# A change to a kernel

A Trainium2 kernel in Tile. Each change is traced through the code before it is run; then its result is given, and at the end why.

## The inputs

From the reference program:

~~~python
kernel_name = 'mk_perceiver_d2_seqx_r4_ae4c87'
~~~

The reference program's inputs, by name, type and shape:

~~~text
x: float32 [32, 64, 256]
ctx_1024: float32 [32, 256, 256]
mask_1x1xSxS2_ik1: int32 [1, 1, 64, 256]
L0_xattn_ln1_g: float32 [256]
L0_xattn_ln1_b: float32 [256]
L0_xattn_ln2_g: float32 [256]
L0_xattn_ln2_b: float32 [256]
L0_xattn_Wq: float32 [256, 1024]
L0_xattn_Wkv: float32 [256, 2048]
L0_xattn_Wo: float32 [1024, 256]
L0_attn_Wq: float32 [256, 256]
L0_attn_bq: float32 [256]
L0_attn_Wk: float32 [256, 256]
L0_attn_bk: float32 [256]
L0_attn_Wv: float32 [256, 256]
L0_attn_bv: float32 [256]
L0_attn_gamma: float32 [256]
L0_attn_beta: float32 [256]
L0_ffn_w_gate: int32 [768, 256]
L0_ffn_w_up: int32 [768, 256]
L0_ffn_w_down: int32 [256, 768]
L1_xattn_Wq: float32 [256, 256]
L1_xattn_bq: float32 [256]
L1_xattn_Wk: float32 [256, 256]
L1_xattn_bk: float32 [256]
L1_xattn_Wv: float32 [256, 256]
L1_xattn_bv: float32 [256]
L1_xattn_Wo: float32 [256, 256]
L1_xattn_bo: float32 [256]
L1_attn_ln_w: float32 [256]
L1_attn_ln_b: float32 [256]
L1_attn_Wi: float32 [64, 256]
L1_attn_bi: float32 [64]
L1_attn_Wf: float32 [64, 256]
L1_attn_bf: float32 [64]
L1_attn_Wz: float32 [64, 256]
L1_attn_bz: float32 [64]
L1_attn_Wo: float32 [64, 256]
L1_attn_bo: float32 [64]
L1_attn_Wp: float32 [256, 64]
L1_attn_bp: float32 [256]
L1_ffn_Wr: float32 [256, 8]
L1_ffn_br: float32 [8]
L1_ffn_W1: float32 [8, 256, 1024]
L1_ffn_b1: float32 [8, 1024]
L1_ffn_W2: float32 [8, 1024, 256]
L1_ffn_b2: float32 [8, 256]
~~~

## The kernel

This version passes the check below. Parts that the changes do not touch are left out, as marked.

~~~python
from contextlib import ExitStack
import concourse.bass as bass
import concourse.tile as tile
from concourse import mybir
from concourse.masks import make_identity
from concourse._compat import with_exitstack
F32 = mybir.dt.float32
I32 = mybir.dt.int32
AF = mybir.ActivationFunctionType
ALU = mybir.AluOpType
AX = mybir.AxisListType
P = 128
B, S, D = 32, 64, 256
S2 = 256
NT = B * S
NTILE = NT // P
KD = D // P
EPS = 1e-5
PP = {}
for _n, _w in (
    ("ln1_g", 2), ("ln1_b", 2), ("ln2_g", 2), ("ln2_b", 2), ("a_bq", 2), ("x_bq", 2), ("x_bk", 2),
    ("s_lnw", 2), ("s_lnb", 2), ("s_bi", 1), ("s_bf", 1), ("s_bz", 1), ("s_bo", 1), ("b1", 64),
):
    PP[_n] = (sum(w for _, w in PP.values()), _w)
NPP = sum(w for _, w in PP.values())
ROWS = {}
for _n, _w in (
    ("a_bk", 256), ("a_bv", 256), ("gamma", 256), ("beta", 256), ("x_bv", 256), ("x_bo", 256), ("s_bp", 256), ("br", 8),
# ... lines 29 to 34 stand in the diff
    const = ctx.enter_context(tc.tile_pool(name="const", bufs=1))
    small = ctx.enter_context(tc.tile_pool(name="small", bufs=2))
    psum_scope = ctx.enter_context(ExitStack())
    psum_now = [None]
    n_bufs = {}
    def ps(tag, shape, name):
        return psum_now[0].tile(shape, F32, tag=tag, bufs=n_bufs[tag], name=name)
    def ps_mm(shape, name):
        return ps("mm", shape, name)
    def ps_s(shape, name):
        return ps("s", shape, name)
    def ps_pt(shape, name):
        return ps("pt", shape, name)
    def ps_o(shape, name):
        return ps("o", shape, name)
    turn = [0]
    def evac(o, i):
        turn[0] += 1
        if turn[0] % 2:
            nc.scalar.copy(o, i)
        else:
            nc.vector.tensor_copy(o, i)
# ... lines 57 to 68 stand in the diff
    def row(name):
        at, w = ROWS[name]
        return rows[:, at : at + w]
    ident = const.tile([P, P], F32, tag="ident", name="ident")
    make_identity(nc, ident)
    headind = const.tile([P, 8], F32, tag="headind", name="headind")
    bd = const.tile([P, P], F32, tag="bd", name="bd")
    for t_, pat in ((headind, [[-16, 8]]), (bd, [[-16, 8], [0, 16]])):
        nc.gpsimd.memset(t_, 1.0)
        nc.gpsimd.affine_select(
            out=t_, in_=t_, compare_op=ALU.is_ge, fill=0.0, base=0, pattern=pat, channel_multiplier=1
        )
        neg = [[-s_, n_] for s_, n_ in pat]
        nc.gpsimd.affine_select(
            out=t_, in_=t_, compare_op=ALU.is_ge, fill=0.0, base=15, pattern=neg, channel_multiplier=-1
        )
    hm = const.tile([P, 2], F32, tag="hm", name="hm")
    nc.vector.tensor_reduce(hm, headind.rearrange("p (j i) -> p i j", i=2), AX.X, ALU.add)
# ... lines 87 to 93 stand in the diff
        for i, s_ in enumerate(srcs):
# ... lines 95 to 101 stand in the diff
        nc.vector.tensor_tensor(t_, r, r, ALU.mult)
        nc.vector.tensor_tensor(t_, t_, ve, ALU.mult)
        nc.vector.tensor_scalar(t_, t_, -0.5, 1.5, ALU.mult, ALU.add)
        nc.vector.tensor_tensor(r, r, t_, ALU.mult)
        return mv, r
    def ln_apply(o, src, mv, r, i):
        nc.vector.tensor_scalar(o, src, mv[:, i, 0:1], r[:, i : i + 1], ALU.subtract, ALU.mult)
    def transposed(dst, srcs, name, g=None, b=None):
        n = len(srcs)
        for kd in range(KD):
            pst = ps_pt([P, n * P], f"tr_{name}_{kd}")
            for i, s_ in enumerate(srcs):
                nc.tensor.transpose(pst[:, i * P : (i + 1) * P], s_[:, kd * P : (kd + 1) * P], ident)
            if g is None:
                evac(dst[:, kd, :], pst)
            else:
                nc.vector.tensor_scalar(dst[:, kd, :], pst, ppv(g, kd), ppv(b, kd), ALU.mult, ALU.add)
    def load(name, shape, src, pool, eng=None, dt=F32):
        t_ = pool.tile(shape, dt, tag=name, name=name)
        (eng or nc.sync).dma_start(out=t_, in_=src)
# ... lines 122 to 150 stand in the diff
                r_ = gb[:, k].rearrange("p k f -> p (k f)").unsqueeze(1).to_broadcast([P, width, D])
                nc.gpsimd.tensor_tensor(ap, ap, r_, op)
        wkT = w.tile([P, 8, D], F32, tag="wkT", name="wkT")
        for j2 in range(4):
            pst = ps_pt([P, 4, P], f"wkTp{j2}")
# ... lines 156 to 203 stand in the diff
                    nc.sync.dma_start(
# ... lines 205 to 294 stand in the diff
    lw = ctx.enter_context(tc.tile_pool(name="lw", bufs=1))
    mw = ctx.enter_context(tc.tile_pool(name="mw", bufs=2))
    f_w = {}
    for name, c, n_ in (("f_wg", KD, 768), ("f_wu", KD, 768), ("f_wd", 6, D)):
        f_w[name] = lw.tile([P, c, n_], F32, tag=name, name=name)
    x_wq, x_wk, x_wv = (
        load(n, [P, 2, D], d[n].rearrange("(k p) n -> p k n", p=P), lw) for n in ("x_wq", "x_wk", "x_wv")
    )
    x_wo = lw.tile([P, 2, D], F32, tag="x_wo", name="x_wo")
    for h in range(16):
        c_, j_, i_ = h // 8, h % 8 // 2, h % 2
        nc.sync.dma_start(
            out=x_wo[32 * j_ + 16 * i_ : 32 * j_ + 16 * i_ + 16, c_, :],
            in_=d["x_wo"][P * i_ + 16 * (h // 2) : P * i_ + 16 * (h // 2) + 16, :],
        )
    s_w = load("s_w", [P, KD, D], d["s_w"].rearrange("(k p) n -> p k n", p=P), lw)
    s_wp = load("s_wp", [P, D], d["s_wp"], lw)
    m_wr = load("m_wr", [P, KD, 8], d["m_wr"].rearrange("(k p) n -> p k n", p=P), lw)
    def load_expert(e):
        w1 = mw.tile([P, KD, 1024], F32, tag="w1", name=f"w1_{e}")
        nc.sync.dma_start(out=w1, in_=d["m_w1"][e].rearrange("(k p) n -> p k n", p=P))
        w2 = mw.tile([P, 8, D], F32, tag="w2", name=f"w2_{e}")
        nc.sync.dma_start(out=w2, in_=d["m_w2"][e].rearrange("(k p) n -> p k n", p=P))
        return w1, w2
    def normed(pool, g, name):
        src = x[4 * g : 4 * g + 4]
        mv, r = ln_stats(src, f"{name}{g}")
        xn = []
        for i in range(4):
            n_ = pool.tile([P, D], F32, tag=f"xn{i}", name=f"xn_{name}{g}_{i}")
            ln_apply(n_, src[i], mv, r, i)
            xn.append(n_)
        return xn
    with ExitStack() as s2:
        p1 = s2.enter_context(tc.tile_pool(name="s2p1", bufs=1))
        p2 = s2.enter_context(tc.tile_pool(name="s2p2", bufs=2))
        p3 = s2.enter_context(tc.tile_pool(name="s2p3", bufs=3))
        for name in ("f_wg", "f_wu", "f_wd"):
            dst = f_w[name]
            raw = load(f"{name}_i", [P, dst.shape[1], dst.shape[2]],
                       d[name].rearrange("(k p) n -> p k n", p=P), p1, nc.gpsimd, I32)
            for k in range(dst.shape[1]):
                nc.vector.tensor_scalar(dst[:, k, :], raw[:, k, :], 1.0 / 127.0, None, ALU.mult)
        for g in range(4):
            xn = normed(p2, g, "la")
            xT = p2.tile([P, KD, 512], F32, tag="xT", name=f"xT_la{g}")
            transposed(xT, xn, f"la{g}")
            qT = p2.tile([P, KD, 512], F32, tag="qT", name=f"qT{g}")
            for c in range(2):
                pq = ps_mm([P, 512], f"laq{g}_{c}")
                for kd in range(KD):
                    nc.tensor.matmul(
                        pq, a_wq[:, kd, c * P : (c + 1) * P], xT[:, kd, :], start=(kd == 0), stop=(kd == KD - 1)
                    )
                nc.scalar.activation(qT[:, c, :], pq, AF.Relu, bias=ppv("a_bq", c))
            ys = []
            for t in range(4):
                nm = f"{g}_{t}"
                tk = slice(t * P, (t + 1) * P)
                pkv = ps_mm([P, 512], f"lakv{nm}")
                for kd in range(KD):
                    nc.tensor.matmul(pkv, xT[:, kd, tk], a_wkv[:, kd, :], start=(kd == 0), stop=(kd == KD - 1))
                k_ = p3.tile([P, D], F32, tag="lak", name=f"lak{nm}")
                nc.vector.tensor_tensor(k_, pkv[:, 0:D], row("a_bk"), ALU.add)
                nc.scalar.activation(k_, k_, AF.Relu)
                v_ = p3.tile([P, 2, P + 1], F32, tag="lav", name=f"lav{nm}")
# ... lines 361 to 367 left out
                pc = ps_o([P, 2, P + 8], f"lac{nm}")
                for i in range(2):
                    r_ = slice(64 * i, 64 * i + 64)
                    pk = ps_s([P, 2, P + 1], f"lakvs{nm}_{i}")
# ... lines 372 to 375 left out
                    kvb = p3.tile([P, 2, P + 8], F32, tag="kvb", name=f"kvb{nm}_{i}")
                    nc.vector.tensor_tensor(
                        kvb[:, :, 0:P], pk[:, :, 0:P], bd.unsqueeze(1).to_broadcast([P, 2, P]), ALU.mult
                    )
                    nc.vector.tensor_tensor(
                        kvb[:, :, P : P + 8],
                        pk[:, :, P : P + 1].to_broadcast([P, 2, 8]),
                        headind.unsqueeze(1).to_broadcast([P, 2, 8]),
# ... lines 384 to 393 left out
                den = p3.tile([P, 2, 8], F32, tag="laden", name=f"laden{nm}")
                nc.vector.tensor_scalar(den, pc[:, :, P : P + 8], 1e-6, None, ALU.max)
                nc.vector.reciprocal(den, den)
                y = p2.tile([P, D], F32, tag=f"y{t}", name=f"y{nm}")
                for c in range(2):
                    nc.vector.tensor_tensor(
                        y[:, c * P : (c + 1) * P].rearrange("p (h e) -> p h e", h=8),
                        pc[:, c, 0:P].rearrange("p (h e) -> p h e", h=8),
                        den[:, c, :].unsqueeze(2).to_broadcast([P, 8, 16]),
# ... lines 403 to 405 left out
                ys.append(y)
            mv, r = ln_stats(ys, f"lay{g}")
            for t in range(4):
                y = ys[t]
                ln_apply(y, y, mv, r, t)
# ... lines 411 to 413 left out
        for g in range(4):
# ... lines 415 to 418 left out
            for f in range(6):
                pg = ps_mm([P, 512], f"ffg{g}_{f}")
                pu = ps_s([P, 512], f"ffu{g}_{f}")
                for dst, wt in ((pg, f_w["f_wg"]), (pu, f_w["f_wu"])):
                    for kd in range(KD):
                        nc.tensor.matmul(
                            dst, wt[:, kd, f * P : (f + 1) * P], xT[:, kd, :], start=(kd == 0), stop=(kd == KD - 1)
                        )
                sg = p3.tile([P, 512], F32, tag="sg", name=f"sg{g}_{f}")
                nc.scalar.activation(sg, pg, AF.Silu)
                nc.vector.tensor_tensor(hT[:, f, :], pu, sg, ALU.mult)
            for t in range(4):
                pd = ps_mm([P, D], f"ffd{g}_{t}")
# ... lines 432 to 437 left out
    with ExitStack() as s4:
        p1 = s4.enter_context(tc.tile_pool(name="s4p1", bufs=1))
        p2 = s4.enter_context(tc.tile_pool(name="s4p2", bufs=2))
        p3 = s4.enter_context(tc.tile_pool(name="s4p3", bufs=3))
        psum_now[0] = s4.enter_context(tc.tile_pool(name="s4ps", bufs=1, space=bass.MemoryType.PSUM))
        n_bufs.update(mm=1, s=4, pt=2, o=1)
        mi = p1.tile([P, S2], I32, tag="mi", name="mi")
        for i in range(2):
            nc.sync.dma_start(out=mi[64 * i : 64 * i + 64, :], in_=d["mask"])
        mb = p1.tile([P, S2], F32, tag="mb", name="mb")
# ... lines 448 to 454 left out
        nc.vector.tensor_tensor(
            vd,
            row("x_bv").rearrange("p (c f) -> p c f", c=2),
            ident.unsqueeze(1).to_broadcast([P, 2, P]),
            ALU.mult,
        )
        nc.vector.tensor_reduce(vb, vd, AX.X, ALU.add)
        for g in range(4):
# ... lines 463 to 465 left out
            q = p2.tile([P, 2, 8, 2, S], F32, tag="q", name=f"xq{g}")
            for c in range(2):
                pq = ps_mm([P, 512], f"xaq{g}_{c}")
                for kd in range(KD):
                    nc.tensor.matmul(
                        pq, x_wq[:, kd, c * P : (c + 1) * P], xT[:, kd, :], start=(kd == 0), stop=(kd == KD - 1)
                    )
                for i in range(2):
                    nc.vector.tensor_scalar(
                        q[:, c, :, i, :],
                        pq.rearrange("p (b s) -> p b s", b=8),
# ... lines 477 to 481 left out
            for bp in range(4):
                t = 4 * g + bp
                cT = p2.tile([P, KD, 512], F32, tag="xcT", name=f"xcT{t}")
                nc.sync.dma_start(out=cT, in_=d["ctxT"][t])
                kT = p2.tile([P, 2, 512], F32, tag="xkT", name=f"xkT{t}")
                for c in range(2):
                    pk = ps_mm([P, 512], f"xak{t}_{c}")
                    for kd in range(KD):
                        nc.tensor.matmul(
                            pk, x_wk[:, kd, c * P : (c + 1) * P], cT[:, kd, :], start=(kd == 0), stop=(kd == KD - 1)
                        )
                    nc.scalar.activation(kT[:, c, :], pk, AF.Identity, bias=ppv("x_bk", c))
                v = p2.tile([P, 2, 2, D], F32, tag="xv", name=f"xv{t}")
                for b2 in range(2):
                    pv = ps_mm([P, 2, D], f"xav{t}_{b2}")
                    for kc in range(2):
                        c0 = b2 * S2 + kc * P
                        for kd in range(KD):
                            nc.tensor.matmul(
                                pv[:, kc, :],
                                cT[:, kd, c0 : c0 + P],
# ... lines 503 to 506 left out
                    nc.vector.tensor_copy(v[:, b2], pv)
                oT = p2.tile([P, 2, 2, S], F32, tag="xoT", name=f"xoT{t}")
                for c in range(2):
                    nm = f"{t}_{c}"
                    scs = [ps_s([P, 2, S2], f"xsc{nm}_{j}") for j in range(4)]
                    for b2 in range(2):
                        for j in range(4):
                            r_ = slice(32 * j, 32 * j + 32)
                            nc.tensor.matmul(
                                scs[j][:, b2, :],
                                q[r_, c, 2 * bp + b2].rearrange("p i s -> p (i s)"),
                                kT[r_, c, b2 * S2 : (b2 + 1) * S2],
# ... lines 519 to 522 left out
                    sm = p3.tile([P, 2, 4], F32, tag="xsm", name=f"xsm{nm}")
                    pr = p2.tile([P, 2, 4, S2], F32, tag="xpr", name=f"xpr{nm}")
                    for j in range(4):
                        for b2 in range(2):
                            ne = p3.tile([P, S2], F32, tag="xne", name=f"xne{nm}_{j}_{b2}")
                            nmax = p3.tile([P, 1], F32, tag="xnm", name=f"xnm{nm}_{j}_{b2}")
                            nc.vector.tensor_tensor_reduce(
                                ne, scs[j][:, b2, :], mb, 1.0, 3.0e38, ALU.add, ALU.min, nmax
                            )
                            nc.scalar.activation(
                                pr[:, b2, j, :], ne, AF.Exp, bias=nmax, scale=-1.0, accum_out=sm[:, b2, j : j + 1]
                            )
                    nc.vector.reciprocal(sm, sm)
                    ra = p3.tile([P, 2, 4, 32], F32, tag="xra", name=f"xra{nm}")
                    for b2 in range(2):
                        nc.vector.tensor_tensor(
                            ra[:, b2],
                            sm[:, b2].unsqueeze(2).to_broadcast([P, 4, 32]),
                            hsel.rearrange("p i e -> p (i e)").unsqueeze(1).to_broadcast([P, 4, 32]),
                            ALU.mult,
                        )
                    pR = ps_mm([P, 2, P], f"xrT{nm}")
                    for b2 in range(2):
                        nc.tensor.matmul(
                            pR[:, b2, :], ra[:, b2].rearrange("p j e -> p (j e)"), ident, start=True, stop=True
                        )
                    rT = p3.tile([P, 2, P], F32, tag="xrT", name=f"xrTs{nm}")
                    nc.scalar.copy(rT, pR)
                    po = ps_o([P, 2, P], f"xpo{nm}")
                    for b2 in range(2):
                        pTs = []
                        for kc in range(2):
                            pT_ps = ps_pt([P, 4, P], f"xpTp{nm}_{b2}_{kc}")
                            for j in range(4):
                                nc.tensor.transpose(
                                    pT_ps[:, j, :], pr[:, b2, j, kc * P : (kc + 1) * P], ident
                                )
                            pT = p3.tile([P, 4, P], F32, tag="xpT", name=f"xpT{nm}_{b2}_{kc}", bufs=4)
                            evac(pT, pT_ps)
                            pTs.append(pT)
                        for kc in range(2):
                            for j in range(4):
                                nc.tensor.matmul(
                                    po[32 * j : 32 * j + 32, b2, :],
                                    v[:, b2, kc, P * c + 32 * j : P * c + 32 * j + 32],
# ... lines 568 to 571 left out
                    om = p3.tile([P, 2, 2, S], F32, tag="xom", name=f"xom{nm}")
                    nc.vector.tensor_tensor(
                        om.rearrange("p b i s -> p b (i s)"), po, rT, ALU.mult
                    )
                    nc.vector.scalar_tensor_tensor(
                        oT[:, c], om[:, :, 0, :], vb[:, c : c + 1], om[:, :, 1, :], ALU.add, ALU.add
                    )
                nc.gpsimd.tensor_tensor(x[t], x[t], row("x_bo"), ALU.add)
                pw = ps_mm([P, D], f"xpw{t}")
                for c in range(2):
                    nc.tensor.matmul(
                        pw, oT[:, c].rearrange("p b s -> p (b s)"), x_wo[:, c, :], start=(c == 0), stop=(c == 1)
                    )
                nc.vector.tensor_tensor(x[t], pw, x[t], ALU.add)
    psum_late = ctx.enter_context(tc.tile_pool(name="psum2", bufs=1, space=bass.MemoryType.PSUM))
    psum_now[0] = psum_late
    n_bufs.update(mm=3, s=2, pt=2, o=1)
    NB = B // 2
    with ExitStack() as s5:
        p1 = s5.enter_context(tc.tile_pool(name="s5p1", bufs=1))
        p2 = s5.enter_context(tc.tile_pool(name="s5p2", bufs=2))
        xTs = []
        for g in range(4):
            xn = normed(p2, g, "sl")
            mv, r = ln_stats(xn, f"sl2_{g}")
            for i in range(4):
                ln_apply(xn[i], xn[i], mv, r, i)
            xT = p1.tile([P, KD, 512], F32, tag=f"slT{g}", name=f"slT{g}")
            transposed(xT, xn, f"sl{g}", "s_lnw", "s_lnb")
            xTs.append(xT)
        def gate_tile(name):
            return p1.tile([P, NB, S + 1], F32, tag=name, name=name)
        li, lf, m, fs, iz, c_ = (gate_tile(n) for n in ("g_li", "g_lf", "g_m", "g_fs", "g_iz", "g_c"))
        z = p1.tile([P, NB, S], F32, tag="g_z", name="g_z")
        o = p1.tile([P, NB, S], F32, tag="g_o", name="g_o")
        tmp = p1.tile([P, NB, S], F32, tag="g_tmp", name="g_tmp")
        for t_, val in ((li, 0.0), (lf, -1e30), (fs, 0.0), (iz, 0.0)):
            nc.vector.memset(t_[:, :, 0:1], val)
        for n, bias in enumerate(("s_bi", "s_bf", "s_bz", "s_bo")):
            for gg in range(2):
                pg = ps_mm([P, 512], f"slg{n}_{gg}")
# ... lines 613 to 622 left out
                bs = slice(8 * gg, 8 * gg + 8)
                if n < 2:
                    dst = (li, lf)[n][:, bs, 1:]
                    nc.vector.tensor_scalar(dst, pgv, ppv(bias), -20.0, ALU.add, ALU.max)
                    nc.vector.tensor_scalar(dst, dst, 20.0, None, ALU.min)
                else:
                    nc.scalar.activation((z, o)[n - 2][:, bs, :], pgv, (AF.Tanh, AF.Sigmoid)[n - 2], bias=ppv(bias))
# ... lines 630 to 632 left out
        nc.vector.tensor_tensor(tmp, m[:, :, 0:S], lf[:, :, 1:], ALU.add)
        nc.vector.tensor_tensor(tmp, tmp, m[:, :, 1:], ALU.subtract)
        nc.scalar.activation(fs[:, :, 1:], tmp, AF.Exp)
        tmp2 = p1.tile([P, NB, S], F32, tag="g_tmp2", name="g_tmp2")
        nc.gpsimd.tensor_tensor(tmp2, li[:, :, 1:], m[:, :, 1:], ALU.subtract)
        nc.scalar.activation(tmp2, tmp2, AF.Exp)
        nc.vector.tensor_tensor(iz[:, :, 1:], tmp2, z, ALU.mult)
        nc.vector.tensor_tensor_scan(flat(c_), flat(fs), flat(iz), 0.0, ALU.mult, ALU.add)
        hT = p1.tile([P, NB, S], F32, tag="g_h", name="g_h")
        nc.scalar.activation(hT, c_[:, :, 1:], AF.Tanh)
        nc.vector.tensor_tensor(hT, hT, o, ALU.mult)
        for t in range(NTILE):
            hh, bb = divmod(2 * t, NB)
            r_ = slice(64 * hh, 64 * hh + 64)
            nc.gpsimd.tensor_tensor(x[t], x[t], row("s_bp"), ALU.add)
            pw = ps_mm([P, D], f"slp{t}")
            nc.tensor.matmul(
                pw, hT[r_, bb : bb + 2, :].rearrange("p b s -> p (b s)"), s_wp[r_, :], start=True, stop=True
            )
            nc.vector.tensor_tensor(x[t], pw, x[t], ALU.add)
    E = 8
    CB = 3
    with ExitStack() as s6:
        p1 = s6.enter_context(tc.tile_pool(name="s6p1", bufs=1))
        p2 = s6.enter_context(tc.tile_pool(name="s6p2", bufs=2))
        p3 = s6.enter_context(tc.tile_pool(name="s6p3", bufs=3))
        dram = s6.enter_context(tc.tile_pool(name="s6d", bufs=1, space=bass.MemoryType.DRAM))
# ... lines 660 to 662 left out
        nc.scalar.dma_start(
            out=b2r.rearrange("p e d -> p (e d)"),
            in_=d["m_b2"].rearrange("e d -> (e d)").unsqueeze(0).to_broadcast([P, E * D]),
# ... lines 666 to 672 left out
        sp1 = iota("sp1", [P, NTILE], [[P, NTILE]], 1, 1)
        c8 = iota("c8", [P, E], [[-16, E]], 0, 1)
        i8 = iota("i8", [P, E], [[1, E]], 0, 0)
        rk = iota("rk", [P, NTILE, E], [[0, NTILE], [1, E]], 1, 0)
        nc.vector.reciprocal(rk, rk)
        rst = p1.tile([P, NTILE, E], F32, tag="rst", name="rst")
# ... lines 679 to 684 left out
        nc.vector.tensor_reduce(vals[:, P : P + 1], c8, AX.X, ALU.add)
# ... lines 686 to 689 left out
        before = p1.tile([P, P], F32, tag="before", name="before")
# ... lines 691 to 693 left out
        thr = iota("thr", [P, E, NTILE - CB], [[0, E], [P, NTILE - CB]], CB * P, 0)
        lg = ps_o([P, NTILE, E], "lg")
# ... lines 696 to 713 left out
        def te(name):
            return p1.tile([P, NTILE, E], F32, tag=name, name=name)
        def t1(name):
            return p1.tile([P, NTILE, 1], F32, tag=name, name=name)
        def spread(t_):
            return t_.to_broadcast([P, NTILE, E])
        def flat8(t_):
            return t_.rearrange("p t e -> p (t e)")
        xs, zs, s1_, s2_, df, pw_ = (te(n) for n in ("xs", "zs", "s1", "s2", "df", "pw"))
        mx, tau, fm, sl = (t1(n) for n in ("mx", "tau", "fm", "sl"))
        nc.vector.tensor_tensor(xs, lg, row("br").unsqueeze(1).to_broadcast([P, NTILE, E]), ALU.add)
        nc.vector.tensor_reduce(mx, xs, AX.X, ALU.max)
        nc.vector.tensor_tensor(xs, xs, spread(mx), ALU.subtract)
        nc.vector.tensor_scalar(xs, xs, 0.5, None, ALU.mult)
        for t in range(NTILE):
# ... lines 729 to 741 left out
        nc.vector.tensor_reduce(tau, df, AX.X, ALU.max)
        nc.vector.tensor_scalar(tau, tau, -2.0, None, ALU.add)
        def mass():
            nc.vector.tensor_tensor(df, xs, spread(tau), ALU.subtract)
            nc.vector.scalar_tensor_tensor(pw_, df, 0.0, df, ALU.max, ALU.mult)
            nc.vector.tensor_reduce(fm, pw_, AX.X, ALU.add)
        mass()
        nc.vector.tensor_scalar(df, df, 0.0, None, ALU.max)
        nc.vector.tensor_reduce(sl, df, AX.X, ALU.add)
        nc.vector.reciprocal(sl, sl)
# ... lines 752 to 754 left out
        nc.vector.reciprocal(fm, fm)
        nc.vector.tensor_tensor(pw_, pw_, spread(fm), ALU.mult)
        gate = p1.tile([P, E, NTILE], F32, tag="gate", name="gate")
        nc.vector.scalar_tensor_tensor(gate.rearrange("p e t -> p t e"), pw_, 1e-9, pw_, ALU.is_gt, ALU.mult)
        gT_ps = ps_pt([P, P], "gT_ps")
        nc.tensor.transpose(gT_ps, gate.rearrange("p e t -> p (e t)"), ident)
# ... lines 761 to 763 left out
        nc.scalar.copy(gT, gT_ps)
# ... lines 765 to 767 left out
        pcb = ps_s([P, 1], "pcb")
        nc.tensor.matmul(pcb, before, cnt, start=True, stop=True)
        pce = ps_s([P, E], "pce")
        nc.tensor.matmul(pce, cnt.to_broadcast([P, P]), headind, start=True, stop=True)
# ... lines 772 to 777 left out
        nc.vector.tensor_scalar(top, end, float(CB * P), None, ALU.min)
# ... lines 779 to 785 left out
        def lookup(name, nb, sel_, rows_, s_of, count):
# ... lines 787 to 803 left out
            for k in range(nb):
                nc.vector.scalar_tensor_tensor(
                    junk, rl_s[:, k, 0:P], s_of[:, k : k + 1], rg[:, k, :], ALU.is_equal, ALU.mult,
                    accum_out=gs[:, k : k + 1],
# ... lines 808 to 856 left out
        def more_front(name):
            def lt(n, shape, dt=F32):
# ... lines 859 to 878 left out
            b2 = lt("b2m", [P, D])
# ... lines 880 to 898 left out
            at = PP["b1"][0]
# ... lines 900 to 947 left out
def _laid_out(i):
    import numpy as np
    def cols(v):
        return v.reshape(-1, P).T
    def twice(v):
        return np.concatenate([v, v]).reshape(P, 1)
    ctx = i["ctx_1024"].reshape(B, S2, D)
    pp = {
# ... lines 956 to 962 left out
    rows = {
# ... lines 964 to 983 left out
def kernel(**inputs):
# ... lines 985 to 988 left out
    arrays, args = {}, {}
    for name, a in _laid_out({k: np.asarray(v) for k, v in inputs.items()}).items():
        a = np.ascontiguousarray(a)
        arrays[f"in_{name}"] = a
        args[name] = nc.dram_tensor(f"in_{name}", a.shape, mybir.dt.from_np(a.dtype), kind="ExternalInput").ap()
# ... lines 994 to 998 left out
~~~

## The check

Each version is built for the chip and then run in the instruction-level simulator with its race detector on. The run must end, and the outputs must be finite and agree with the reference within bounds. A version can fail by a data race, a semaphore race, a deadlock, NaN or inf, wrong values, a read of memory that it has not written, or a refusal by the build. The simulator fills memory that was never written with NaN and refuses most reads of bytes that still belong to an earlier tile. Tile gives a tile its slot at its first write; tiles of one tag take their slots in the order in which the code first writes them, while other ready work may be reordered; a deadlock over slots is found when the kernel is built.

## Change 1, to the kernel above

~~~diff
--- before.py
+++ after.py
@@ -29,6 +29,45 @@
 ):
     ROWS[_n] = (sum(w for _, w in ROWS.values()), _w)
 NROWS = sum(w for _, w in ROWS.values())
+class Weave:
+    def __init__(self, tc, nc, banks):
+        self.tc, self.nc, self.now, self.at = tc, nc, 0.0, {}
+        self.banks = {tag: [0.0] * n for tag, n in banks.items()}
+    def mm(self, *args, **kw):
+        self.tc.keep_in_program_order(self.nc.tensor.matmul(*args, **kw))
+    def tr(self, *args):
+        self.tc.keep_in_program_order(self.nc.tensor.transpose(*args))
+    def post(self, key, delay=0.0):
+        self.at[key] = self.now + delay
+    def run(self, lanes):
+        todo = []
+        for lane in lanes:
+            req = next(lane, None)
+            if req is not None:
+                todo.append([lane, self.now, req])
+        while todo:
+            best = None
+            for entry in todo:
+                _, last, (cost, after, banks, hold, need) = entry
+                start = max(last + after, self.now)
+                for key in need:
+                    start = max(start, self.at.get(key, float("inf")))
+                for tag, n in banks.items():
+                    start = max(start, sorted(self.banks[tag])[n - 1])
+                if best is None or start < best[0]:
+                    best = start, entry
+            start, entry = best
+            assert start < float("inf"), "every lane waits"
+            lane, _, (cost, after, banks, hold, need) = entry
+            self.now = entry[1] = start + cost
+            for tag, n in banks.items():
+                free = sorted(self.banks[tag])
+                self.banks[tag] = free[n:] + [self.now + hold] * n
+            entry[2] = next(lane, None)
+            if entry[2] is None:
+                todo.remove(entry)
+def step(cost, after=0.0, banks=None, hold=0.0, need=()):
+    return cost, after, banks or {}, hold, need
 @with_exitstack
 def kernel_body(ctx: ExitStack, tc: tile.TileContext, d: dict, out: bass.AP):
     nc = tc.nc
@@ -57,12 +96,14 @@
     x = []
     for t in range(NTILE):
         xt = const.tile([P, D], F32, tag=f"x{t}", name=f"x{t}")
-        nc.sync.dma_start(out=xt, in_=d["x"][t * P : (t + 1) * P, :])
         x.append(xt)
     pp = const.tile([P, NPP], F32, tag="pp", name="pp")
-    nc.scalar.dma_start(out=pp, in_=d["pp"])
     rows = const.tile([P, NROWS], F32, tag="rows", name="rows")
-    nc.gpsimd.dma_start(out=rows, in_=d["rows"].to_broadcast([P, NROWS]))
+    def load_x(t):
+        nc.sync.dma_start(out=x[t], in_=d["x"][t * P : (t + 1) * P, :])
+    nc.sync.dma_start(out=pp, in_=d["pp"])
+    for t in range(2):
+        load_x(t)
     def ppv(name, j=0):
         at = PP[name][0] + j
         return pp[:, at : at + 1]
@@ -87,7 +128,7 @@
     nc.vector.tensor_scalar(hm, hm, -0.25, None, ALU.mult)
     mhalf = const.tile([P, 16], F32, tag="mhalf", name="mhalf")
     nc.gpsimd.memset(mhalf, -0.5)
-    def ln_stats(srcs, name):
+    def ln_stats(srcs, name, twice=False):
         n = len(srcs)
         st = small.tile([P, n, 6], F32, tag=f"st{n}", name=f"st_{name}")
         mv = small.tile([P, n, 2], F32, tag=f"mv{n}", name=f"mv_{name}")
@@ -95,7 +136,10 @@
             nc.vector.bn_stats(st[:, i, :], s_)
             nc.vector.bn_aggr(mv[:, i, :], st[:, i, :])
         ve = small.tile([P, n], F32, tag=f"ve{n}", name=f"ve_{name}")
-        nc.vector.tensor_scalar(ve, mv[:, :, 1], EPS, None, ALU.add)
+        if twice:
+            nc.vector.tensor_scalar(ve, mv[:, :, 1], 1.0 + EPS, EPS * EPS, ALU.mult, ALU.add)
+        else:
+            nc.vector.tensor_scalar(ve, mv[:, :, 1], EPS, None, ALU.add)
         r = small.tile([P, n], F32, tag=f"r{n}", name=f"r_{name}")
         nc.gpsimd.tensor_tensor(r, ve, mhalf[:, 0:n], ALU.pow)
         t_ = small.tile([P, n], F32, tag=f"t{n}", name=f"t_{name}")
@@ -122,29 +166,31 @@
         return t_
     G = 4
     SK = S2 + S
-    a_wq = load("a_wq", [P, KD, D], d["a_wq"].rearrange("(k p) n -> p k n", p=P), const, nc.gpsimd)
-    a_wkv = load("a_wkv", [P, KD, 2 * D], d["a_wkv"].rearrange("(k p) n -> p k n", p=P), const, nc.gpsimd)
+    a_wq = const.tile([P, KD, D], F32, tag="a_wq", name="a_wq")
+    a_wkv = const.tile([P, KD, 2 * D], F32, tag="a_wkv", name="a_wkv")
     with ExitStack() as s1:
         w = s1.enter_context(tc.tile_pool(name="s1w", bufs=1))
         p2 = s1.enter_context(tc.tile_pool(name="s1p2", bufs=2))
         p3 = s1.enter_context(tc.tile_pool(name="s1p3", bufs=3))
         psum_now[0] = s1.enter_context(tc.tile_pool(name="s1ps", bufs=1, space=bass.MemoryType.PSUM))
         n_bufs.update(mm=2, s=2, pt=2, u=2)
+        wv1 = Weave(tc, nc, n_bufs)
+        mm, tr, post = wv1.mm, wv1.tr, wv1.post
         wq = w.tile([P, KD, 1024], F32, tag="wq", name="wq")
-        nc.scalar.dma_start(out=wq, in_=d["l0x_wq"].rearrange("(k p) n -> p k n", p=P))
         wk = w.tile([P, KD, 1024], F32, tag="wk", name="wk")
-        nc.scalar.dma_start(out=wk, in_=d["l0x_wkv"][:, 0:1024].rearrange("(k p) n -> p k n", p=P))
         wv = w.tile([P, KD, 1024], F32, tag="wv", name="wv")
-        nc.scalar.dma_start(out=wv, in_=d["l0x_wkv"][:, 1024:2048].rearrange("(k p) n -> p k n", p=P))
         wo = w.tile([P, 8, D], F32, tag="wo", name="wo")
-        nc.gpsimd.dma_start(out=wo, in_=d["l0x_wo"].rearrange("(k p) n -> p k n", p=P))
+        def load_w(dst, name, cols=slice(None)):
+            nc.sync.dma_start(out=dst, in_=d[name][:, cols].rearrange("(k p) n -> p k n", p=P))
+        load_w(wk, "l0x_wkv", slice(0, 1024))
+        load_w(wq, "l0x_wq")
         gb = w.tile([P, 4, KD, P], F32, tag="gb", name="gb")
         for n, name in enumerate(("ln1_g", "ln1_b", "ln2_g", "ln2_b")):
             pst = ps_pt([P, KD, P], f"gbp{n}")
             for kd in range(KD):
                 col = p2.tile([P, P], F32, tag="gbcol", name=f"gbcol{n}_{kd}")
                 nc.vector.tensor_copy(col, ppv(name, kd).to_broadcast([P, P]))
-                nc.tensor.transpose(pst[:, kd, :], col, ident)
+                tr(pst[:, kd, :], col, ident)
             evac(gb[:, n], pst)
         def affine(ap, n, width):
             for k, op in ((n, ALU.mult), (n + 1, ALU.add)):
@@ -156,48 +202,14 @@
             for jj in range(2):
                 for kd in range(KD):
                     j = 2 * j2 + jj
-                    nc.tensor.transpose(pst[:, 2 * jj + kd, :], wk[:, kd, j * P : (j + 1) * P], ident)
+                    tr(pst[:, 2 * jj + kd, :], wk[:, kd, j * P : (j + 1) * P], ident)
             evac(wkT[:, 2 * j2 : 2 * j2 + 2].rearrange("p j f -> p (j f)"), pst.rearrange("p a f -> p (a f)"))
-        for g in range(B // G):
-            mv, r = ln_stats(x[2 * g : 2 * g + 2], f"x0_{g}")
-            la = p2.tile([P, 2, D], F32, tag="la", name=f"la{g}")
-            for i in range(2):
-                ln_apply(la[:, i, :], x[2 * g + i], mv, r, i)
-            mv, r = ln_stats([la[:, i, :] for i in range(2)], f"a0_{g}")
-            for i in range(2):
-                ln_apply(la[:, i, :], la[:, i, :], mv, r, i)
-            affine(la, 2, 2)
-            ls = p2.tile([P, 2, D], F32, tag="ls", name=f"ls{g}")
-            nc.sync.dma_start(out=ls[0:64], in_=la[64:128])
-            nc.sync.dma_start(out=ls[64:128], in_=la[0:64])
-            lt = p2.tile([P, KD, G * S], F32, tag="latT", name=f"latT{g}")
-            transposed(lt, [la[:, i, :] for i in range(2)], f"lat{g}")
-            q = w.tile([P, 8, G * S], F32, tag="q", name=f"q{g}")
-            for j2 in range(4):
-                pq = ps_mm([P, 2, G * S], f"pq{g}_{j2}")
-                for jj in range(2):
-                    for kd in range(KD):
-                        nc.tensor.matmul(
-                            pq[:, jj],
-                            wq[:, kd, (2 * j2 + jj) * P : (2 * j2 + jj + 1) * P],
-                            lt[:, kd, :],
-                            start=(kd == 0),
-                            stop=(kd == KD - 1),
-                        )
-                nc.scalar.mul(q[:, 2 * j2 : 2 * j2 + 2, :], pq, 0.125)
-            qk = w.tile([P, KD, G, 8, 2, S], F32, tag="qk", name=f"qk{g}")
-            for j in range(8):
-                pqk = [ps_mm([P, KD, G * S], f"pqk{g}_{j}_{i}") for i in range(2)]
-                for kd in range(KD):
-                    for i in range(2):
-                        h_ = slice(64 * i, 64 * i + 64)
-                        nc.tensor.matmul(
-                            pqk[i][:, kd], wkT[h_, j, kd * P : (kd + 1) * P], q[h_, j, :], start=True, stop=True
-                        )
-                for i in range(2):
-                    evac(qk[:, :, :, j, i, :], pqk[i].rearrange("p k (b s) -> p k b s", b=G))
-            for bp in range(2):
-                t = 2 * g + bp
+        groups, tiles, batches = {}, {}, {}
+        T4 = 0.72
+        def context_lane():
+            for t in range(NTILE):
+                if t >= 2:
+                    yield step(0.0, 0.0, need=[("u", 2 * (t - 2) + 1)])
                 cx = p2.tile([P, 4, D], F32, tag="cx", name=f"cx{t}")
                 for b2 in range(2):
                     b = 2 * t + b2
@@ -205,90 +217,202 @@
                         out=cx[:, 2 * b2 : 2 * b2 + 2, :],
                         in_=d["ctx"][b * S2 : (b + 1) * S2, :].rearrange("(t p) d -> p t d", p=P),
                     )
+                if t == 0:
+                    load_w(wv, "l0x_wkv", slice(1024, 2048))
+                    load_w(wo, "l0x_wo")
+                if t + 2 < NTILE:
+                    load_x(t + 2)
+                if t == 2:
+                    nc.sync.dma_start(out=a_wq, in_=d["a_wq"].rearrange("(k p) n -> p k n", p=P))
+                    nc.sync.dma_start(out=a_wkv, in_=d["a_wkv"].rearrange("(k p) n -> p k n", p=P))
+                    nc.sync.dma_start(out=rows, in_=d["rows"].to_broadcast([P, NROWS]))
                 mvc, rc = ln_stats([cx[:, i, :] for i in range(4)], f"c{t}")
                 for i in range(4):
                     ln_apply(cx[:, i, :], cx[:, i, :], mvc, rc, i)
                 affine(cx, 0, 4)
-                uT = w.tile([P, KD, 8, 2, 2, S], F32, tag="uT", name=f"uT{t}")
-                for b2 in range(2):
-                    nm = f"{t}_{b2}"
-                    cT = p2.tile([P, KD, SK + S], F32, tag="cT", name=f"cT{nm}")
-                    transposed(cT[:, :, S:SK], [cx[:, 2 * b2 + i, :] for i in range(2)], f"c{nm}")
-                    b4 = 2 * bp + b2
-                    for c0 in (0, SK):
-                        nc.gpsimd.tensor_copy(cT[:, :, c0 : c0 + S], lt[:, :, b4 * S : (b4 + 1) * S])
-                    lk = [la, ls] if b2 == 0 else [ls, la]
-                    prs = [p3.tile([P, 2 * SK], F32, tag="pr", name=f"pr{nm}_{jp}", bufs=5) for jp in range(4)]
-                    pT = [[], []]
+                tiles[t] = {"cx": cx}
+                post(("cx", t), 18.0)
+        def query_lane():
+            for g in range(B // G):
+                if g >= 2:
+                    yield step(0.0, 0.0, need=[("u", G * (g - 2) + G - 1)])
+                mv, r = ln_stats(x[2 * g : 2 * g + 2], f"x0_{g}", twice=True)
+                la = p2.tile([P, 2, D], F32, tag="la", name=f"la{g}")
+                for i in range(2):
+                    ln_apply(la[:, i, :], x[2 * g + i], mv, r, i)
+                affine(la, 2, 2)
+                ls = p2.tile([P, 2, D], F32, tag="ls", name=f"ls{g}")
+                nc.sync.dma_start(out=ls[0:64], in_=la[64:128])
+                nc.sync.dma_start(out=ls[64:128], in_=la[0:64])
+                yield step(T4, 12.0, {"pt": 1}, 1.0)
+                lt = p2.tile([P, KD, G * S], F32, tag="latT", name=f"latT{g}")
+                pst = ps_pt([P, KD, G * S], f"tr_lat{g}")
+                for kd in range(KD):
+                    for i in range(2):
+                        tr(pst[:, kd, i * P : (i + 1) * P], la[:, i, kd * P : (kd + 1) * P], ident)
+                nc.scalar.copy(lt, pst)
+                groups[g] = {"la": la, "ls": ls, "lt": lt}
+                post(("lt", g), 1.0)
+                q = w.tile([P, 8, G * S], F32, tag="q", name=f"q{g}")
+                for j2 in range(4):
+                    yield step(1.8, 0.0 if j2 else 1.0, {"mm": 1}, 1.0)
+                    pq = ps_mm([P, 2, G * S], f"pq{g}_{j2}")
                     for jj in range(2):
-                        k0 = 0 if jj else S
-                        pTp = [ps_pt([P, 4, P], f"pTp{nm}_{jj}_{n}") for n in range(2)]
+                        for kd in range(KD):
+                            mm(
+                                pq[:, jj],
+                                wq[:, kd, (2 * j2 + jj) * P : (2 * j2 + jj + 1) * P],
+                                lt[:, kd, :],
+                                start=(kd == 0),
+                                stop=(kd == KD - 1),
+                            )
+                    nc.scalar.mul(q[:, 2 * j2 : 2 * j2 + 2, :], pq, 0.125)
+                if g:
+                    yield step(0.0, 0.0, need=[("sc", G * g - 1)])
+                qk = w.tile([P, KD, G, 8, 2, S], F32, tag="qk", name=f"qk{g}")
+                groups[g]["qk"] = qk
+                for n in range(8):
+                    j = 2 * (n % 4) + n // 4
+                    tag = ("mm", "s")[n % 2]
+                    yield step(0.95, 0.0 if n else 1.0, {tag: 2}, 1.0)
+                    pqk = [ps(tag, [P, KD, G * S], f"pqk{g}_{j}_{i}") for i in range(2)]
+                    for kd in range(KD):
+                        for i in range(2):
+                            h_ = slice(64 * i, 64 * i + 64)
+                            mm(pqk[i][:, kd], wkT[h_, j, kd * P : (kd + 1) * P], q[h_, j, :], start=True, stop=True)
+                    for i, copy in ((0, nc.scalar.copy), (1, nc.vector.tensor_copy)):
+                        copy(qk[:, :, :, j, i, :], pqk[i].rearrange("p k (b s) -> p k b s", b=G))
+                    post(("qk", g, j), 1.1)
+        def key_lane():
+            for b in range(B):
+                t, b2 = divmod(b, 2)
+                need = [("cx", t), ("lt", b // G)]
+                if b >= 2:
+                    need.append(("sc", b - 2))
+                yield step(T4, 0.0, {"pt": 1}, 1.0, need=need)
+                lt, b4 = groups[b // G]["lt"], b % G
+                cx = tiles[t]["cx"]
+                cT = p2.tile([P, KD, SK + S], F32, tag="cT", name=f"cT{t}_{b2}")
+                for c0 in (0, SK):
+                    nc.gpsimd.tensor_copy(cT[:, :, c0 : c0 + S], lt[:, :, b4 * S : (b4 + 1) * S])
+                pst = ps_pt([P, KD, S2], f"tr_c{t}_{b2}")
+                for kd in range(KD):
+                    for i in range(2):
+                        tr(pst[:, kd, i * P : (i + 1) * P], cx[:, 2 * b2 + i, kd * P : (kd + 1) * P], ident)
+                nc.scalar.copy(cT[:, :, S:SK], pst)
+                batches[b] = {"cT": cT}
+                post(("cT", b), 1.2)
+        def score_lane():
+            for b in range(B):
+                nm = f"{b // 2}_{b % 2}"
+                b4 = b % G
+                need = [("cT", b)]
+                if b >= 2:
+                    need.append(("T", b - 2))
+                prs = None
+                for jj in range(2):
+                    k0 = 0 if jj else S
+                    for jp in range(4):
+                        j = 2 * jp + jj
+                        yield step(1.08, 0.0, {"s": 1}, 1.9, need=need + [("qk", b // G, j)])
+                        if prs is None:
+                            cT, qk = batches[b]["cT"], groups[b // G]["qk"]
+                            prs = [
+                                p3.tile([P, 2 * SK], F32, tag="pr", name=f"pr{nm}_{i}", bufs=8) for i in range(4)
+                            ]
+                            batches[b]["prs"] = prs
+                        sc = ps_s([P, SK], f"sc{nm}_{j}")
+                        for kd in range(KD):
+                            mm(
+                                sc,
+                                qk[:, kd, b4, j].rearrange("p i s -> p (i s)"),
+                                cT[:, kd, k0 : k0 + SK],
+                                start=(kd == 0),
+                                stop=(kd == KD - 1),
+                            )
+                        nmax = p3.tile([P, 1], F32, tag="nmax", name=f"nmax{nm}_{j}", bufs=4)
+                        nc.vector.tensor_reduce(nmax, sc, AX.X, ALU.max, negate=True)
+                        sm = p3.tile([P, 1], F32, tag="sm", name=f"sm{nm}_{j}", bufs=4)
+                        pr = prs[jp][:, jj * SK : (jj + 1) * SK]
+                        nc.scalar.activation(pr, sc, AF.Exp, bias=nmax, accum_out=sm)
+                        nc.vector.reciprocal(sm, sm)
+                        nc.vector.tensor_scalar(pr, pr, sm, None, ALU.mult)
+                    post(("pr", b, jj), 3.2)
+                post(("sc", b))
+        def applied_lane():
+            for b in range(B):
+                t, b2 = divmod(b, 2)
+                nm = f"{t}_{b2}"
+                bp = t % 2
+                pT = [[], []]
+                for jj in range(2):
+                    for n in range(2):
+                        yield step(T4, 0.0, {"pt": 1}, 1.0, need=[("pr", b, jj)])
+                        prs = batches[b]["prs"]
+                        pTp = ps_pt([P, 4, P], f"pTp{nm}_{jj}_{n}")
                         for jp in range(4):
-                            j = 2 * jp + jj
-                            sc = ps_s([P, SK], f"sc{nm}_{j}")
-                            for kd in range(KD):
-                                nc.tensor.matmul(
-                                    sc,
-                                    qk[:, kd, b4, j].rearrange("p i s -> p (i s)"),
-                                    cT[:, kd, k0 : k0 + SK],
-                                    start=(kd == 0),
-                                    stop=(kd == KD - 1),
-                                )
-                            nmax = p3.tile([P, 1], F32, tag="nmax", name=f"nmax{nm}_{j}", bufs=4)
-                            nc.vector.tensor_reduce(nmax, sc, AX.X, ALU.max, negate=True)
-                            sm = p3.tile([P, 1], F32, tag="sm", name=f"sm{nm}_{j}", bufs=4)
-                            pr = prs[jp][:, jj * SK : (jj + 1) * SK]
-                            nc.scalar.activation(pr, sc, AF.Exp, bias=nmax, accum_out=sm)
-                            nc.vector.reciprocal(sm, sm)
-                            nc.vector.tensor_scalar(pr, pr, sm, None, ALU.mult)
-                            for n in range(2):
-                                c0 = n * P + (S if jj else 0)
-                                nc.tensor.transpose(pTp[n][:, jp, :], pr[:, c0 : c0 + P], ident)
+                            c0 = jj * SK + n * P + (S if jj else 0)
+                            tr(pTp[:, jp, :], prs[jp][:, c0 : c0 + P], ident)
+                        pT_ = p2.tile([P, 4, P], F32, tag=f"pT{jj}{n}", name=f"pT{nm}_{jj}_{n}")
+                        (nc.vector.tensor_copy if n else nc.scalar.copy)(pT_, pTp)
+                        pT[jj].append(pT_)
+                yield step(T4, 0.0, {"pt": 1}, 1.0)
+                pl_ps = ps_pt([P, 4, P], f"plp{nm}")
+                for jp in range(4):
+                    tr(pl_ps[:, jp, :], prs[jp][:, S2 : S2 + P], ident)
+                post(("T", b))
+                pl = p2.tile([P, 4, P], F32, tag="pl", name=f"pl{nm}")
+                nc.scalar.copy(pl, pl_ps)
+                batches.pop(b)
+                cx, la, ls = tiles[t]["cx"], groups[b // G]["la"], groups[b // G]["ls"]
+                lk = [la, ls] if b2 == 0 else [ls, la]
+                for kd in range(KD):
+                    f_ = slice(kd * P, (kd + 1) * P)
+                    pus = []
+                    for jj in range(2):
+                        need = [("po", t - 1)] if jj == 0 and b2 == 0 and t else []
+                        yield step(1.75, 0.0, {"u": 1}, 3.6 - 1.75 * jj, need=need)
+                        pus.append(ps("u", [P, 4, P], f"pu{nm}_{kd}_{jj}"))
                         for n in range(2):
-                            pT_ = p2.tile([P, 4, P], F32, tag=f"pT{jj}{n}", name=f"pT{nm}_{jj}_{n}")
-                            evac(pT_, pTp[n])
-                            pT[jj].append(pT_)
-                    pl_ps = ps_pt([P, 4, P], f"plp{nm}")
-                    for jp in range(4):
-                        nc.tensor.transpose(pl_ps[:, jp, :], prs[jp][:, S2 : S2 + P], ident)
-                    pl = p2.tile([P, 4, P], F32, tag="pl", name=f"pl{nm}")
-                    evac(pl, pl_ps)
-                    for kd in range(KD):
-                        f_ = slice(kd * P, (kd + 1) * P)
-                        pus = [ps("u", [P, 4, P], f"pu{nm}_{kd}_{jj}") for jj in range(2)]
-                        for jj in range(2):
-                            for n in range(2):
-                                nc.tensor.matmul(
-                                    pus[jj], cx[:, 2 * b2 + n, f_], pT[jj][n], start=(n == 0), stop=False
-                                )
-                        for jj in range(2):
-                            h_ = slice(64 * jj, 64 * jj + 64)
-                            nc.tensor.matmul(pus[jj], lk[jj][h_, bp, f_], pl[h_], start=False, stop=True)
-                        for jj in range(2):
-                            evac(
-                                uT[:, kd, 4 * jj : 4 * jj + 4, :, b2, :],
-                                pus[jj].rearrange("p j (i s) -> p j i s", i=2),
-                            )
-                oT = p2.tile([P, 8, P], F32, tag="oT", name=f"oT{t}")
+                            mm(pus[jj], cx[:, 2 * b2 + n, f_], pT[jj][n], start=(n == 0), stop=False)
+                    yield step(0.9)
+                    for jj in range(2):
+                        h_ = slice(64 * jj, 64 * jj + 64)
+                        mm(pus[jj], lk[jj][h_, bp, f_], pl[h_], start=False, stop=True)
+                    if b2 == 0 and kd == 0:
+                        tiles[t]["uT"] = w.tile([P, KD, 8, 2, 2, S], F32, tag="uT", name=f"uT{t}")
+                    uT = tiles[t]["uT"]
+                    for jj, copy in ((0, nc.scalar.copy), (1, nc.vector.tensor_copy)):
+                        copy(uT[:, kd, 4 * jj : 4 * jj + 4, :, b2, :], pus[jj].rearrange("p j (i s) -> p j i s", i=2))
+                post(("u", b), 1.1)
+        def projection_lane():
+            for t in range(NTILE):
+                oT = p2.tile([P, 8, P], F32, tag="oT", name=f"oT{t}", bufs=1)
                 for j4 in range(2):
+                    yield step(2.5, 0.0, {"mm": 1}, 1.0, need=[("u", 2 * t + 1)])
+                    uT = tiles[t]["uT"]
                     po = ps_mm([P, 4, P], f"po{t}_{j4}")
                     for jj in range(4):
                         j = 4 * j4 + jj
                         at = 4 * (j % 2) + j // 2
                         for kd in range(KD):
                             for i in range(2):
-                                nc.tensor.matmul(
+                                mm(
                                     po[64 * i : 64 * i + 64, jj, :],
                                     wv[:, kd, j * P + 64 * i : j * P + 64 * i + 64],
                                     uT[:, kd, at, i].rearrange("p b s -> p (b s)"),
                                     start=(kd == 0),
                                     stop=(kd == KD - 1),
                                 )
-                    evac(oT[:, 4 * j4 : 4 * j4 + 4, :], po)
+                    nc.scalar.copy(oT[:, 4 * j4 : 4 * j4 + 4, :], po)
+                post(("po", t))
+                tiles.pop(t)
+                yield step(3.6, 1.0, {"mm": 1}, 0.8)
                 pw = ps_mm([P, D], f"pw{t}")
                 for j in range(8):
-                    nc.tensor.matmul(pw, oT[:, j, :], wo[:, j, :], start=(j == 0), stop=(j == 7))
+                    mm(pw, oT[:, j, :], wo[:, j, :], start=(j == 0), stop=(j == 7))
                 nc.vector.tensor_tensor(x[t], pw, x[t], ALU.add)
+        wv1.run([query_lane(), context_lane(), key_lane(), score_lane(), applied_lane(), projection_lane()])
     psum_now[0] = psum_scope.enter_context(tc.tile_pool(name="psum", bufs=1, space=bass.MemoryType.PSUM))
     n_bufs.clear()
     n_bufs.update(mm=3, s=2, pt=2, o=1)
~~~

### Trace

1. Hunks in order.
 - `Weave` and `step`: a build-time list scheduler that fixes the order in which generator lanes emit code; `mm`/`tr` go through `tc.keep_in_program_order`.
 - Loads: `x[t]` tiles are still allocated, but only `load_x(0)`, `load_x(1)` and `pp` are loaded up front. The `rows`, `a_wq` and `a_wkv` loads move later.
 - `ln_stats(..., twice)`: one fused double normalisation.
 - s1 weights: `wk`, `wq` first on sync; `wv`, `wo` in the context lane.
 - Group loop replaced by six lanes: query, context, key, score, applied, projection. Tags la, ls, latT, q, qk, cx, cT, pr (bufs 8), pT, pl, uT, oT (bufs 1); PSUM tags mm, s, pt, u with 2 each.

2. `twice`. The first variance is v, the second is v/(v+e). The product of the two rstds is 1/sqrt(v + e(v+e)) = 1/sqrt(v(1+e) + e^2). The code has `1.0 + EPS, EPS * EPS`. The mean after the first step is zero, so one application suffices. This agrees.

3. Moved weights. `wk` and `wq` are emitted before `wkT` and the lanes. `wv` and `wo` are emitted at context t=0, which runs in the first `next(lane)` round, before projection. `rows` is emitted at t=2; no printed s1 line calls `row(...)`. `a_wq`/`a_wkv` are read only after s1. These close.

4. PSUM. Tags mm, s, pt, u with 2 slots each make 8 tiles of at most 2 KiB: `[P, 2, 256]` F32 is 2 KiB, `[P, 320]` is less. All 8 banks are used, none exceeded. In `pus`, jj=0 and jj=1 have a tile each, so each accumulation group has its own bank.

5. Slots of `pr`. Each batch writes 4, with 8 slots, and `need.append(("T", b - 2))` puts the earlier batch's transposes first in the code. `cT` has 2 slots and `("sc", b - 2)` does the same. `cx` has 2 and waits for `("u", 2*(t-2)+1)`. Code order releases each slot before the next write.

6. Who writes `x[t]` before the query lane reads it? Query group g reads `x[2 * g : 2 * g + 2]`. Context t emits `load_x(t + 2)`, so x[2g+1] comes from context t = 2g-1.
 - g=0: x0, x1, loaded up front.
 - g=1: x2, x3, from context t=0 and 1, which run in the first `next` round without a yield.
 - g=2: x4 from context t=2, x5 from context t=3.
 Query g=2 waits on `("u", G * (g - 2) + G - 1)` = ("u", 3). Context t=3 waits on `("u", 2 * (t - 2) + 1)` = ("u", 3). Both wait for the same key with zero cost and zero `after`.

7. Which one runs first on that key? `start = max(last + after, self.now)`, raised to `self.at[key]`, is equal for two lanes already waiting. The choice is `if best is None or start < best[0]`, strict, so the earlier entry in `todo` wins. The list is `[query_lane(), context_lane(), ...]`, and unfinished entries keep their places. The query lane wins if it is already at that yield.

8. Is it there in time? The model times are run by hand.
 - Query g=0 starts at 12.0; its four q steps end at 20.92. Keys 0 and 1 run until 22.36. The eight qk steps run from 22.36 to 30.11.
 - Query g=1 emits its statistics, then yields with `after` 12. Its transposes run at 42.33 and its q steps at 44.85 to 52.05, after which it waits on ("sc", 3).
 - Scores and applied steps alternate: sc0 at 42.33, T0 at 59.25, sc1 at 64.24, sc2 at 79.75, u0 at 81.75, T1 at 84.81, sc3 at 97.85.
 - The applied lane is then still in b=1, at kd=1.

9. After sc3 at 97.85, qk of g=1 starts at 99.60. The applied lane fits in its jj=1 step (101.50 to 103.25) and its 0.9 step (105.15 to 106.05), which posts ("u", 1) for 107.15. Context t=2 resumes at 107.95 and emits `load_x(4)`, then waits on ("u", 3). The qk steps end near 110.57, and the query lane yields for g=2 on ("u", 3).

10. Could ("u", 3) already be posted by then? The applied lane has only begun b=2 at 107.95. Nearly all of b=2 and all of b=3 remain, each about 12.4 of tensor time. The margin is far larger than any rounding in the hand run. Both lanes are therefore waiting when u3 is posted, and the query lane resumes first.

11. What does it emit? `ln_stats(x[2 * g : 2 * g + 2], f"x0_{g}", twice=True)` with g=2, so `nc.vector.bn_stats(st[:, i, :], s_)` on x[5]. At that point `nc.sync.dma_start(out=x[t], ...)` has been emitted for t = 0 to 4 only. The context lane emits x[5] on its own turn, later. Tile derives dependencies from the order of accesses in code, so the later DMA is ordered after this read, not before it. x[5] has no earlier writer: the initial loop now only calls `const.tile`.

12. Could another write cover it? The projection writes `x[t]` only at its own t, and x[5] would need u11 first. Nothing does. The same coincidence recurs in the formulas: query g waits on u(4g-5), and so does context 2g-1, for g = 2 to 7.

13. Remaining places. The sync-queue `ls` copies cross partitions by DMA, which is legal, and Tile orders them. Key 4 needs cx2, posted for 125.95, and lt1, so the lanes still advance; no wait cycle shows. `keep_in_program_order` is not described by the printed lines; its behaviour is not used for the verdict.

14. Weighing: steps 7 to 11 give a read of x[5] with no prior write, fixed at build time by the lane order and so independent of the run's schedule. It comes before any value could be wrong: the simulator reads unwritten bytes. NaN further on would be a consequence. The forecast is a read of memory that was never written.

Verdict before the run: it reads memory that it has not written, or goes out of bounds (chance of passing: 5 in 100).

### Result

The version read memory that it had not written, or went out of bounds.

~~~text
RuntimeError: Attempt to read data for sbuf tensor x5_66 (id: 11) accessed memory that's uninitialized
~~~

## Trying a fix

Steps 6 to 12 found this fault: the message's `x5` is the `x[5]` that query group g=2 reads before context t=3 emits `load_x(5)`, both waiting on ("u", 3). A repair must emit each load under an earlier key; raising the load distance to three does so for every group.

~~~diff
--- before.py
+++ after.py
@@ -103,5 +103,5 @@
         nc.sync.dma_start(out=x[t], in_=d["x"][t * P : (t + 1) * P, :])
     nc.sync.dma_start(out=pp, in_=d["pp"])
-    for t in range(2):
+    for t in range(3):
         load_x(t)
     def ppv(name, j=0):
@@ -221,6 +221,6 @@
                     load_w(wv, "l0x_wkv", slice(1024, 2048))
                     load_w(wo, "l0x_wo")
-                if t + 2 < NTILE:
-                    load_x(t + 2)
+                if t + 3 < NTILE:
+                    load_x(t + 3)
                 if t == 2:
                     nc.sync.dma_start(out=a_wq, in_=d["a_wq"].rearrange("(k p) n -> p k n", p=P))
~~~

Now x[2g+1] comes from context 2g-2, which waits on u(4g-7), two batches before the query lane's u(4g-5). Loads 0 to 2 stand up front and contexts 0 to 12 emit 3 to 15, so each is loaded once. The tiles are in `const` with their own tags, so no slot or byte is added. The build already completed; a race or wrong value that the read hid is the remaining risk. Chance of passing: 88 in 100.

The patched version passed the check.

The run confirms that no read of unwritten `x` bytes is left within the check; the patched version was not run on a chip. It cures the fault and keeps the lanes, at the cost of putting x[2] ahead of `wk` and `wq` on the sync queue. "A repair must emit each load under an earlier key" is too strong: loads in `query_lane()` before `ln_stats` would also serve, and groups 0 and 1 wait on no such key.

## Why change 1 failed

The rule comes from the code and the settled behaviour of the build: dependencies follow program order, so a tile's writer has to be emitted before its first reader.

Before the change, one up-front loop loaded every `x[t]` before any group code, so no order between lanes was needed.

A chip would be harmed as well: the statistics of x[5] and its half of `la` in group 2 would be computed from whatever SBUF held (not run).

The trace in hindsight. Steps 6 and 7 decided it, and both hold: the shared key and the strict comparison that lets the first lane win. Step 11 holds too and names the tile.

Recounted: 4g-5 for both waits, with g = 2 to 7; query g=0 q steps ending at 20.92, keys to 22.36, qk to 30.11; 3.6 + 8.8 = 12.4 of tensor time per applied batch. The later model times, such as 97.85 and 107.95, were not recounted. The verdict needs only that both lanes already wait when ("u", 3) is posted.

In the patched version the two lanes still share that key, but the context turn behind it now loads x[6], which group 2 does not read. Its pass settles the doubts over `pr`, `cT`, `cx` and wait cycles as far as the check goes. Step 13 left `keep_in_program_order` open and did not rest on it.

To carry over. When loads move from an up-front loop into one of several lanes emitted by a build-time scheduler, check for every reader in another lane that a key or the same lane's order puts the load first. Where two lanes wait on the same key, work out which one the tie-break resumes.
